# A change to a kernel

A Trainium2 kernel in raw Bass. Each change is traced through the code before it is run; then its result is given, and at the end why.

## The inputs

From the reference program:

~~~python
kernel_name = 'mk_flamingo_gated_d2_seqx_r8_8f09aa'
~~~

The reference program's inputs, by name, type and shape:

~~~text
x: float32 [1, 1024, 128]
ctx_768: float32 [1, 6404, 96]
mask_BxS_bf1: bool [1, 1024]
mask_BxS2_bf1: bool [1, 6404]
g_xattn: float32 [2]
g_ffn: float32 [2]
L0_xattn_Wq: float32 [128, 128]
L0_xattn_Wk: float32 [96, 128]
L0_xattn_Wv: float32 [96, 128]
L0_xattn_W_film_in: float32 [128, 256]
L0_xattn_b_film_in: float32 [256]
L0_xattn_W_film_out: float32 [128, 256]
L0_xattn_b_film_out: float32 [256]
L0_xattn_g_norm_in: float32 [128]
L0_xattn_b_norm_in: float32 [128]
L0_xattn_g_norm_out: float32 [128]
L0_xattn_b_norm_out: float32 [128]
L0_xattn_g_ffn: float32 [128]
L0_xattn_b_ffn: float32 [128]
L0_xattn_W1: float32 [128, 512]
L0_xattn_b1: float32 [512]
L0_xattn_W2: float32 [512, 128]
L0_xattn_b2: float32 [128]
L0_xattn_log_dt: float32 [128]
L0_xattn_A_re: float32 [128, 64]
L0_xattn_A_im: float32 [128, 64]
L0_xattn_C_re: float32 [128, 64]
L0_xattn_C_im: float32 [128, 64]
L0_xattn_D_skip: float32 [128]
L0_xattn_mod_gate: float32 []
L0_ffn_U1: float32 [128, 32]
L0_ffn_V1: float32 [32, 512]
L0_ffn_b1: float32 [512]
L0_ffn_U2: float32 [512, 32]
L0_ffn_V2: float32 [32, 128]
L0_ffn_b2: float32 [128]
L1_xattn_wq: float32 [128, 128]
L1_xattn_bq: float32 [128]
L1_xattn_wk: float32 [96, 128]
L1_xattn_bk: float32 [128]
L1_xattn_wv: float32 [96, 128]
L1_xattn_bv: float32 [128]
L1_xattn_wo: float32 [128, 128]
L1_xattn_bo: float32 [128]
L1_ffn_gate_w: float32 [128, 8]
L1_ffn_gate_b: float32 [8]
L1_ffn_w1: float32 [8, 128, 512]
L1_ffn_b1: float32 [8, 512]
L1_ffn_w2: float32 [8, 512, 128]
L1_ffn_b2: float32 [8, 128]
L1_ffn_ln_g: float32 [128]
L1_ffn_ln_b: float32 [128]
~~~

## The kernel

This version passes the check below. Parts that the changes do not touch are left out, as marked.

~~~python
import numpy as np
import concourse.bass as bass
from concourse import mybir
from contextlib import ExitStack
F32 = mybir.dt.float32
BF16 = mybir.dt.bfloat16
U8 = mybir.dt.uint8
U32 = mybir.dt.uint32
I32 = mybir.dt.int32
ALU = mybir.AluOpType
ACT = mybir.ActivationFunctionType
AX = mybir.AxisListType
P = 128
T = 1024
NT = T // P
TB = 512
NB = T // TB
D = 128
DC = 96
G = 6404
NG = -(-G // P)
GP = NG * P
GROUP = 512
NGROUP = -(-GP // GROUP)
H0, DH0, TOPK = 4, 32, 32
# ... lines 26 to 33 left out
PIECE = 128
NPIECE = G // PIECE
MASKED = -1.0e30
LOWEST = -3.0e38
# ... lines 38 to 41 left out
SPARE = []
def take_wait(eng, spare=SPARE):
    eng.sem_inc(spare[0], 1)
def take_part(eng, spare=SPARE):
    eng.sem_inc(spare[0], 1)
class Chain:
    def __init__(self, eng, sem):
        self.eng, self.sem, self.n, self.turn = eng, sem, 0, 0
    def __call__(self, ins, before_max=False):
        ins.then_inc(self.sem, 1)
        self.n += 1
        self.eng.wait_ge(self.sem, self.turn + self.n)
        if before_max:
            take_wait(self.eng)
# ... lines 56 to 63 left out
def program(nc, A, whole):
    stage_sems = {}
    stage = [0]
    def S(name):
        if name not in stage_sems:
            stage_sems[name] = nc.alloc_semaphore(name=f"{name}_{stage[0]}")
        return stage_sems[name]
    def next_stage():
        nc.clear_and_free_semaphores(list(stage_sems.values()))
# ... lines 73 to 77 left out
        ln_stats.n = 0
    def sb(ctx, name, shape, dt=F32):
        return ctx.enter_context(nc.sbuf_tensor(name, shape, dt))
    SPARE[:] = [whole.enter_context(nc.semaphore("spare"))]
    V, C, M, PL = nc.vector, nc.scalar, nc.tensor, nc.gpsimd
    dchain = Chain(V, S("dve_chain"))
    achain = Chain(C, S("act_chain"))
    pchain = Chain(PL, S("pool_chain"))
    chains = ((dchain, "dve_chain"), (achain, "act_chain"), (pchain, "pool_chain"))
# ... lines 87 to 96 stand in the diff
    kabs = sb(whole, "kabs", [P, NGROUP])
    kabs1 = sb(whole, "kabs1", [P, 1])
    quarter = sb(whole, "quarter", [P, 1])
    gt = sb(whole, "gt", [P, 4])
# ... lines 101 to 105 left out
    c_t = sb(whole, "c_t", [P, NT, D])
# ... lines 107 to 111 left out
    def ln_stats(src, ready, wait=True):
        for t in range(NT):
            V.bn_stats(stats[:, t, :], src[:, t, :]).then_inc(S("ln_stats"), 1)
        ln_stats.n += NT
        V.wait_ge(S("ln_stats"), ln_stats.n)
        for t in range(NT):
            last = V.bn_aggr(mv[:, t, :], stats[:, t, :])
            last.then_inc(S("ln_stats"), 1)
        ln_stats.n += NT
        V.wait_ge(S("ln_stats"), ln_stats.n)
        V.tensor_scalar(vare[:, :], mv[:, :, 1], LN_EPS, None, ALU.add).then_inc(ready, 1)
    ln_stats.n = 0
# ... lines 124 to 126 left out
    def ln_apply(dst, src, done, count, out_sem):
        V.wait_ge(done, count)
        dchain(V.reciprocal(rstd[:, :], sdev[:, :]))
        for t in range(NT):
            V.tensor_scalar(dst[:, t, :], src[:, t, :], mv[:, t, 0:1], rstd[:, t:t + 1],
                            ALU.subtract, ALU.mult).then_inc(out_sem, 1)
    def transpose_tiles(src, bank, done):
        for t in range(NT):
            last = M.transpose(ps[:, bank + t // 4, (t % 4) * P:(t % 4 + 1) * P], src[:, t, :], ident[:, :])
        last.then_inc(done, 1)
    taps = sb(whole, "taps", [P, NT, D])
# ... lines 138 to 147 stand in the diff
        wk1 = sb(b1, "wk1", [DC, P])
        wv = sb(b1, "wv", [DC, 2 * P])
        bk1 = sb(b1, "bk1", [P, 1])
        bv1 = sb(b1, "bv1", [P, P])
# ... lines 152 to 181 left out
        STORE_LAG = 3
# ... lines 183 to 186 left out
        with nc.Block() as block:
            @block.sync
            def _(sp):
                sp.dma_start(x_first[:, :, :], A["x"][0].rearrange("(n p) d -> p n d", p=P)).then_inc(S("x_in"), 16)
                sp.dma_start(ident[:, :], A["ident"]).then_inc(S("w_in"), 16)
# ... lines 192 to 201 left out
                def store(j):
                    wj = width(j)
                    sp.wait_ge(S("k1_h"), j + 1)
                    sp.wait_ge(S("k1_split"), j + 1)
                    sp.dma_start(k1_parts[:, :, j * GROUP:j * GROUP + wj].rearrange("l p g -> p l g"),
                                 kl1[:, j % 2, :, 0:wj]).then_inc(S(f"k1_out{j % 2}"), 16)
                    sp.wait_ge(S("v1_evac"), j + 1)
# ... lines 209 to 215 stand in the diff
                        sp.wait_ge(S("ctxT_ps"), i - NR + 1)
                    if i == NGROUP - 1:
                        sp.wait_ge(S("ctx_pad"), 1)
                        full = (G - i * GROUP) // P
# ... lines 220 to 222 left out
                        sp.dma_start(ctx_in[0:lastv, i % NR, full, :],
                                     A["ctx_768"][0, G - lastv:G, :]).then_inc(S(f"ctx_in{i % NR}"), 16)
                    else:
                        sp.dma_start(ctx_in[:, i % NR, :, :],
                                     A["ctx_768"][0, i * GROUP:(i + 1) * GROUP, :]
                                     .rearrange("(c p) d -> p c d", p=P)).then_inc(S(f"ctx_in{i % NR}"), 16)
# ... lines 229 to 234 stand in the diff
            @block.gpsimd
            def _(pool):
# ... lines 237 to 241 left out
                PL.memset(quarter[:, :], QUARTER).then_inc(S("quarter_ready"), 1)
                PL.memset(mask8[:, :], 0).then_inc(S("mask8_zero"), 1)
                pool.wait_ge(S("mask8_zero"), 1)
                PL.memset(v1g[:, :, :, :, DH1:VW], 1.0).then_inc(S("v1_ones"), 1)
                pool.wait_ge(S("v1_ones"), 1)
                PL.dma_start(bv1[:, :], A["L1_xattn_bv"].partition_broadcast(P)).then_inc(S("bv_in"), 16)
                PL.dma_start(bk1[:, :], A["L1_xattn_bk"].rearrange("(p a) -> p a", a=1)).then_inc(S("bk_in"), 16)
                pool.wait_ge(S("mask8_zero"), 1)
                full = G // NG
                PL.dma_start(mask8[0:full, :], A["mask_BxS2_bf1"][0, 0:full * NG].rearrange("(p c) -> p c", c=NG))\
                    .then_inc(S("mask_in"), 16)
                PL.dma_start(mask8[full:full + 1, 0:G - full * NG],
                             A["mask_BxS2_bf1"][0:1, full * NG:G]).then_inc(S("mask_in"), 16)
# ... lines 255 to 277 left out
            def _(act):
# ... lines 279 to 287 left out
                def s4_b_trig():
                    act.wait_ge(S("mag_ready"), 1)
                    C.activation(table_(mag), table_(mag), ACT.Exp).then_inc(S("mag_exp"), 1)
# ... lines 291 to 297 left out
                def s4_a_trig():
# ... lines 299 to 306 left out
                    C.activation(table_(mag), table_(mag), ACT.Exp).then_inc(S("mag_exp"), 1)
# ... lines 308 to 344 left out
            def _(dve):
# ... lines 346 to 433 left out
                    V.tensor_tensor(taps[0:1, 0, :], taps[0:1, 0, :], dskip[0:1, :], ALU.add).then_inc(S("taps_ready"), 1)
# ... lines 435 to 441 stand in the diff
                dchain(V.reduce_sum(opened[:, :], openf[:, :], AX.X))
                dve.wait_ge(S("bv_in"), 16)
                dve.wait_ge(S("v1_ones"), 1)
                for i in range(NGROUP):
                    w, r = width(i), i % 2
                    if i == NGROUP - 4:
                        dve.wait_ge(S("ctxT_ps"), NGROUP - NR)
                        V.memset(ctx_in[:, (NGROUP - 1) % NR, :, :], 0.0).then_inc(S("ctx_pad"), 1)
# ... lines 450 to 469 left out
            @block.tensor
# ... lines 471 to 477 stand in the diff
                last.then_inc(S("q_ps"), 1)
                def turn(i):
                    pe.wait_ge(S(f"ctx_in{i % NR}"), 16 * (i // NR + 1) + (16 if i == NGROUP - 1 else 0))
# ... lines 481 to 486 left out
                for i in range(NGROUP):
# ... lines 488 to 496 left out
                    if i >= 1:
                        pe.wait_ge(S("v0_evac"), i)
# ... lines 499 to 510 left out
                pe.wait_ge(S("v0_evac"), NGROUP)
                pe.wait_ge(S("v1_evac"), NGROUP)
                pe.wait_ge(S("k0_evac"), NGROUP)
                pe.wait_ge(S("k1_evac"), NGROUP)
# ... lines 515 to 521 left out
    NI = H0 * NT
    NBK = -(-GP // 512)
# ... lines 524 to 557 stand in the diff
        junk = sb(b2, "junk", [P, TOPK])
        hidden = sb(b2, "hidden", [P, NI])
        odd, odd2 = cand[:, 0, 0:NI], cand[:, 0, NI:2 * NI]
        odd1, miss = cand[:, 0, 2 * NI:2 * NI + 1], cand[0:1, 0, 2 * NI + 1:2 * NI + 2]
        BOTH_TABLE = "natural_log_exp_and_others"
        def group(g):
# ... lines 564 to 633 stand in the diff
                    g0, g1 = group(g)
                    if n >= SLOTS:
                        below = [c for c in range(NCH) if CUTS[c] < g1]
                        act.wait_ge(S("kept"), kept_by(n - SLOTS, min(below[-1], LOW - 1)))
# ... lines 638 to 667 stand in the diff
                    s = n % SLOTS
                    act.wait_ge(S("lowered"), n + 1)
                    C.activation(both[:, home(n), chunk(LOW)], both[:, home(n), chunk(LOW)], ACT.Exp, bias=shift[:, s:s + 1])\
                        .then_inc(S("exped_low"), 1)
                def queries(n):
                    t, h = divmod(n, H0)
                    if t:
# ... lines 675 to 727 stand in the diff
                def mask_chunk(n, c):
                    s = n % SLOTS
                    dve.wait_ge(S("exped"), kept_by(n, c))
# ... lines 731 to 737 stand in the diff
                    done = n * STEPS + k
                    if k == 0:
                        dve.wait_ge(S("maxed"), (n + 1) * NGRP)
                        V.max(cand[:, b, 0:FEW], cand[:, b, SHORT:LONG]).then_inc(S("picked"), 1)
                    elif k == STEPS:
                        dve.wait_ge(S("picked"), done)
                        V.reduce_max(top40[:, n, 39:40], cand[:, b, LONG - NPIECE:LONG], AX.X).then_inc(S("hid"), 1)
                    elif k % 2:
                        r = k // 2
                        dve.wait_ge(S("picked"), done)
                        if k == 1:
                            V.tensor_scalar(hidden[:, n:n + 1], cand[:, b, FEW - 1:FEW], 0.0, None, ALU.add)\
                                .then_inc(S("hid"), 1)
                        V.max(top40[:, n, 8 * r:8 * r + 8], short).then_inc(S("picked"), 1)
                    else:
                        r = k // 2 - 1
                        dve.wait_ge(S("picked"), done)
                        take_wait(dve)
# ... lines 756 to 765 stand in the diff
                        dve.wait_ge(S("evac"), n * NGRP + g + 1)
                    c0 = p * PIECE
                    c1 = G if G - c0 < 2 * PIECE else c0 + PIECE
                    eight = cand[:, n % 2, FEW:LONG].rearrange("p (r q) -> p r q", q=NPIECE)[:, :, p]
                    last = V.max(eight, srow[:, n % SLOTS, c0:c1])
                    if p == NPIECE - 1 or (p + 1) * PIECE == (g + 1) * GCOL:
                        last.then_inc(S("maxed"), 1)
                for n in range(NI):
                    if n >= 2:
                        dve.wait_ge(S("picked"), (n - 1) * STEPS)
                        dve.wait_ge(S("hid"), 2 * (n - 1))
                    for p in range(NPIECE):
                        maxes(n, p)
                        if n and p <= STEPS:
                            pick(n - 1, p)
# ... lines 781 to 789 stand in the diff
                dchain(V.tensor_tensor(odd, odd2, top40[:, :, TOPK], ALU.is_gt))
                dchain(V.tensor_tensor(odd2, top40[:, :, TOPK - 1], top40[:, :, TOPK], ALU.subtract))
                dchain(V.tensor_scalar(odd2, odd2, 2.0 ** -80, None, ALU.is_lt))
                dchain(V.tensor_tensor(odd, odd, odd2, ALU.add))
                dchain(V.tensor_tensor(odd2, top40[:, :, TOPK - 1], top40[:, :, TOPK - 1], ALU.mult))
                dchain(V.tensor_scalar(odd2, odd2, 2.0 ** 50, None, ALU.is_gt))
# ... lines 796 to 833 stand in the diff
            junk = sb(b3, "junkg", [P, TOPK])
            junk2 = sb(b3, "junk2", [P, D])
            exg, pg, pgT = (sb(b3, n, [P, 2, 512]) for n in ("exg", "pg", "pgT"))
# ... lines 837 to 842 left out
            with nc.Block() as block:
                @block.gpsimd
                def _(pool):
                    PL.memset(c_t[:, :, :], 0.0).then_inc(S("c_zero"), 1)
                    PL.memset(onesb[:, :], 1.0).then_inc(S("g_ones"), 1)
                    PL.memset(QZ[:, :, :], 0.0).then_inc(S("qz"), 1)
                    pool.wait_ge(S("qz"), 1)
                    for h in range(H0):
                        rows_ = slice(DH0 * h, DH0 * (h + 1))
                        PL.tensor_copy(QZ[rows_, h, :], Q0[rows_, 0:T]).then_inc(S("qz"), 1)
                        pool.wait_ge(S("qz"), h + 2)
                    with pool.Fori(0, NI) as i:
                        pool.wait_ge(S("g_added"), i + 1)
                        PL.tensor_copy(qg[:, :], QZ[:, :, :].rearrange("p h t -> p (h t)")[:, bass.ds(i * P, P)])\
                            .then_inc(S("g_q"), 1)
# ... lines 858 to 863 stand in the diff
                        j, w = e % NBK, bank_width(e % NBK)
                        pe.wait_ge(S("g_read"), i * 2 * NBK + e + 1)
                        M.matmul(ps[:, e % 2, 0:w], qg[:, :], K0[:, j * 512:j * 512 + w], start=True, stop=False)
                        M.matmul(ps[:, e % 2, 0:w], onesb[:, :], mrow[0:1, j * 512:j * 512 + w], start=False, stop=True)\
# ... lines 868 to 873 stand in the diff
                            pe.wait_ge(S("g_q"), i + 1)
# ... lines 875 to 892 left out
                def _(act):
                    act.sem_inc(S("g_read"), 2)
                    with act.Fori(0, NI) as i:
                        for j in range(NBK):
# ... lines 897 to 900 left out
                            C.copy(row[:, j * 512:j * 512 + w], ps[:, j % 2, 0:w]).then_inc(S("g_read"), 1)
                        act.wait_ge(S("g_max"), i + 1)
                        C.activation(junk[:, :], t40[:, :], ACT.Exp, bias=nmax[:, 0:1], accum_out=zsum[:, :]).then_inc(S("g_z"), 1)
# ... lines 904 to 911 left out
                def _(dve):
# ... lines 913 to 916 left out
                    with dve.Fori(0, H0) as h:
                        with dve.Fori(0, NT) as t:
# ... lines 919 to 927 left out
                            V.tensor_scalar(nmax[:, :], t40[:, 0:1], -1.0, None, ALU.mult).then_inc(S("g_max"), 1)
# ... lines 929 to 946 left out
                    dchain.looped(steps_, NI)
# ... lines 948 to 953 stand in the diff
    row6 = {n: sb(whole, "row6_" + n, [P, D]) for n in ("b2", "g_norm_out", "b_norm_out")}
    u1 = sb(whole, "u1", [P, RANK])
    v1w = sb(whole, "v1w", [RANK, HID])
# ... lines 957 to 987 left out
    with ExitStack() as b5:
# ... lines 989 to 1001 left out
        FX, FK0, FK1, IFR, IFN, IFI = 0, 2, 4, 6, 7, 8
# ... lines 1003 to 1008 stand in the diff
                sp.dma_start(bf[:, 0:2 * D], A["L0_xattn_b_film_in"].partition_broadcast(P)).then_inc(S("film_in"), 16)
# ... lines 1010 to 1082 left out
            def _(act):
# ... lines 1084 to 1088 left out
                C.activation(wf[:, :], wf[:, :], ACT.Identity, scale=mg[:, 0:1]).then_inc(S("film_w"), 1)
                C.activation(bf_[:, 1::2, :], bf_[:, 1::2, :], ACT.Identity, scale=mg[:, 0:1]).then_inc(S("film_b"), 1)
# ... lines 1091 to 1095 left out
                C.copy(cT5[:, :], flat(ps[:, 0:2, :])).then_inc(S("cT5_ready"), 1)
                ln_sqrt(1, S("ln_in_var"), S("ln_in_sd"))
                for part in range(2):
                    act.wait_ge(S("spec_k_ps"), part + 1)
                    C.copy(spec_k[:, part, :, :].rearrange("p b c -> p (b c)"), flat(ps[:, 0:2, :])).then_inc(S("spec_k_ready"), 1)
                for half in range(2):
                    act.wait_ge(S("spec_x_ps"), half + 1)
                    C.copy(spec_x[:, :, 4 * half:4 * half + 4, :].rearrange("p a b c -> p a (b c)"),
                           ps[:, 4 + 2 * half:6 + 2 * half, :]).then_inc(S("spec_x_ready"), 1)
# ... lines 1105 to 1115 stand in the diff
                w = lambda t: t[:, :, :]
                dchain(V.tensor_tensor(w(xf), w(xf), every_tile(rowsb["g_norm_in"]), ALU.mult))
# ... lines 1118 to 1154 left out
        with nc.Block() as block:
# ... lines 1156 to 1159 left out
            def _(act):
                act.wait_ge(S("xfT_ps"), 1)
                C.copy(wT[:, :], flat(ps[:, 0:2, :])).then_inc(S("wT_ready"), 1)
# ... lines 1163 to 1178 left out
    with ExitStack() as b6:
        hid = sb(b6, "hid", [P, NB, NF, TB])
        yo = sb(b6, "yo", [P, NT, D])
        with nc.Block() as block:
# ... lines 1183 to 1200 left out
            def _(act):
                C.activation(gt[:, :], gates[:, :], ACT.Tanh).then_inc(S("gt_ready"), 1)
                for u in range(NB * NF):
                    act.wait_ge(S("hid6_ps"), u + 1)
                    C.activation(hid[:, u // NF, u % NF, :], ps[:, u % NF, :], ACT.Gelu,
                                 bias=b1c[:, u % NF:u % NF + 1]).then_inc(S("hid6"), 1)
# ... lines 1207 to 1213 left out
                dchain(V.tensor_tensor(w(xt), w(xt), every_tile(row6["b2"]), ALU.add))
# ... lines 1215 to 1225 left out
    with ExitStack() as b7:
        lowT = sb(b7, "lowT", [RANK, T])
        lowT2 = sb(b7, "lowT2", [RANK, T])
        hid = sb(b7, "hid7", [P, NB, NF, TB])
# ... lines 1230 to 1236 left out
        with nc.Block() as block:
# ... lines 1238 to 1278 left out
            def _(act):
                act.wait_ge(S("low_ps"), 1)
                C.copy(lowT[:, :], flat(ps[0:RANK, 6:8, :])).then_inc(S("low_sb"), 1)
                for u in range(NB * NF):
                    act.wait_ge(S("hid7_ps"), u + 1)
                    C.activation(hid[:, u // NF, u % NF, :], ps[:, u % NF, :], ACT.Gelu_apprx_tanh,
                                 bias=b1c7[:, u % NF:u % NF + 1]).then_inc(S("hid7"), 1)
# ... lines 1286 to 1560 left out
    with ExitStack() as b10:
# ... lines 1562 to 1569 left out
        hid = sb(b10, "hidm", [P, 2, NF, TB])
# ... lines 1571 to 1574 left out
        with nc.Block() as block:
# ... lines 1576 to 1581 left out
            def _(pe):
# ... lines 1583 to 1585 left out
                def hidden(j):
# ... lines 1587 to 1713 left out
~~~

## The check

Each version is built for the chip and then run in the instruction-level simulator with its race detector on. The run must end, and the outputs must be finite and agree with the reference within bounds. A version can fail by a data race, a semaphore race, a deadlock, NaN or inf, wrong values, a read of memory that it has not written, or a refusal by the build. The simulator fills memory that was never written with NaN and refuses most reads of bytes that still belong to an earlier tile.

## Change 1, to the kernel above

~~~diff
--- before.py
+++ after.py
@@ -87,10 +87,11 @@
     ps = whole.enter_context(nc.psum_tensor("ps", [P, 8, 512], F32))
     k1_parts = nc.dram_tensor("k1_parts", [LEVELS, P, GP], BF16).ap()
     v1_rows = nc.dram_tensor("v1_rows", [P, NG, H1 * VW], F32).ap()
+    v0_rows = nc.dram_tensor("v0_rows", [P, NG, D], F32).ap()
+    xn_rows = nc.dram_tensor("xn_rows", [P, NT, D], F32).ap()
     ns_lines = nc.dram_tensor("ns_lines", [LEVELS, H1 * T], BF16).ap()
     mask_line = nc.dram_tensor("mask_line", [3, GP], BF16).ap()
     ident = sb(whole, "ident", [P, P])
-    xn = sb(whole, "xn", [P, NT, D])
     gates = sb(whole, "gates", [P, 4])
     ones = sb(whole, "ones", [P, 1])
     general = sb(whole, "general", [1, 2], I32)
@@ -138,10 +139,11 @@
     l0 = ExitStack()
     K0 = sb(l0, "K0", [P, GP])
     Q0 = sb(l0, "Q0", [P, T])
-    V0 = sb(l0, "V0", [P, NG, D])
     opened = sb(l0, "opened", [P, 1])
     with ExitStack() as b1:
         xnT = flat(c_t)
+        xn_first = sb(b1, "xn_first", [P, NT, D])
+        V0 = sb(b1, "V0", [P, NG, D])
         x_first = sb(b1, "x_first", [P, NT, D])
         wq0 = sb(b1, "wq0", [P, P])
         wk0 = sb(b1, "wk0", [DC, P])
@@ -209,7 +211,13 @@
                     sp.dma_start(v1_rows[:, 4 * j:4 * j + wj // P, :],
                                  v1g[:, j % 2, 0:wj // P, :, :].rearrange("p c h v -> p c (h v)"))\
                         .then_inc(S(f"v1_out{j % 2}"), 16)
+                    sp.wait_ge(S("v0_evac"), j + 1)
+                    sp.dma_start(v0_rows[:, 4 * j:4 * j + wj // P, :], V0[:, 4 * j:4 * j + wj // P, :])\
+                        .then_inc(S("v0_out"), 16)
                 for i in range(NGROUP):
+                    if i == STORE_LAG:
+                        sp.wait_ge(S("xn_ready"), NT)
+                        sp.dma_start(xn_rows, xn_first[:, :, :]).then_inc(S("xn_out"), 16)
                     if i >= STORE_LAG:
                         store(i - STORE_LAG)
                     if i >= NR:
@@ -229,6 +237,8 @@
                 for i in range(NGROUP - STORE_LAG, NGROUP):
                     store(i)
                 sp.wait_ge(S("mask_out"), 48)
+                sp.wait_ge(S("v0_out"), 16 * NGROUP)
+                sp.wait_ge(S("xn_out"), 16)
                 for r in range(2):
                     sp.wait_ge(S(f"k1_out{r}"), 16 * stores(NGROUP, r))
                     sp.wait_ge(S(f"v1_out{r}"), 16 * stores(NGROUP, r))
@@ -435,7 +445,7 @@
                 dchain(V.memset(ones[:, :], 1.0))
                 dve.wait_ge(S("x_in"), 16)
                 ln_stats(x_first, S("ln_var"))
-                ln_apply(xn, x_first, S("ln_sd"), 1, S("xn_ready"))
+                ln_apply(xn_first, x_first, S("ln_sd"), 1, S("xn_ready"))
                 s4_rates()
                 dve.wait_ge(S("mask_in"), 32)
                 dchain(V.tensor_copy(openf[:, :], mask8[:, :]))
@@ -471,7 +481,7 @@
             def _(pe):
                 pe.wait_ge(S("w_in"), 16 * 6)
                 pe.wait_ge(S("xn_ready"), NT)
-                transpose_tiles(xn, 0, S("xnT_ps"))
+                transpose_tiles(xn_first, 0, S("xnT_ps"))
                 pe.wait_ge(S("xnT_sb"), 1)
                 for b in range(NB):
                     last = M.matmul(ps[:, 2 + b, :], wq0[:, :], xnT[:, b * TB:(b + 1) * TB], start=True, stop=True)
@@ -524,34 +534,40 @@
     GBANK = 2
     GCOL = GBANK * 512
     NGRP = -(-G // GCOL)
+    RING = 3
     NTURN = -(-NG // 4)
     CH_OF = [2, 3, 3, 5]
     NCH = len(CH_OF)
     CUTS = [min(4 * P * sum(CH_OF[:c]), G) for c in range(NCH + 1)]
     LOW = NCH - 1
+    LAST = NI - 1
     SLOTS = 3
     STEEP = 2.0 ** 100
-    MASK_AFTER = {29: 0, 39: 1, 47: 2}
-    ADD_ORDER = [0, 3, 1, 2]
-    TURN_ORDER = [0, 1, 8, 9, 10, 11, 12, 2, 3, 4, 5, 6, 7]
+    MASK_AFTER = {41: 0, 45: 1, 49: 2}
     NEEDS = {j: c for c in range(NCH) for j in range(sum(CH_OF[:c]), sum(CH_OF[:c + 1]))}
-    TURNED_BY = {c: max(k for k in range(NTURN) if NEEDS[TURN_ORDER[k]] == c) + 1 for c in range(NCH)}
-    TURN_AT = {(1, 6): (0, 1), (2, 0): (2,), (2, 1): (3,), (2, 2): (4,), (2, 3): (5,), (2, 4): (6,), (2, 5): (7,),
-               (2, 6): (8,), (3, 0): (9,), (3, 1): (10,), (3, 2): (11,), (3, 3): (12,)}
-    SUMS_AT = (3, 5)
+    TURNED_BY = {c: sum(CH_OF[:c + 1]) for c in range(NCH)}
+    SPREAD = [3, 5, 7, 9, 11, 13, 15, 17, 19, 21, 23, 24, 25]
+    HURRIED = list(range(1, NTURN + 1))
+    MEAN_AT, VALUE_AT, SUMS_AT = {}, {}, {}
+    for u in range(NT - 1):
+        first = (H0 * (u + 1) + 2) * NGRP
+        for i in range(NTURN):
+            MEAN_AT[first + (SPREAD if u < NT - 2 else HURRIED)[i]] = (u, i)
+        if u < NT - 2:
+            SUMS_AT[first + SPREAD[-1] + 2] = u
     DEEP = 3
     FEW = 8
     SHORT = FEW + DEEP * NPIECE
     LONG = FEW + 8 * NPIECE
     with ExitStack() as b2:
         srow = sb(b2, "srow", [P, SLOTS, G])
-        both = sb(b2, "both", [P, 2, G])
+        both = sb(b2, "both", [P, 3, G])
         meanT = sb(b2, "meanT", [P, 2, 4 * P])
+        v0_ring = sb(b2, "v0_ring", [P, 2, 4, D])
         qst = sb(b2, "qst", [P, H0, P])
         cand = sb(b2, "cand", [P, 2, LONG])
         top40 = sb(b2, "top40", [P, NI, 40])
         nmax = sb(b2, "nmax", [P, SLOTS])
-        steep = sb(b2, "steep", [P, SLOTS])
         zsum = sb(b2, "zsum", [P, SLOTS])
         lnz = sb(b2, "lnz", [P, SLOTS])
         shift = sb(b2, "shift", [P, SLOTS])
@@ -564,70 +580,90 @@
             return g * GCOL, min((g + 1) * GCOL, G)
         def chunk(c):
             return slice(CUTS[c], CUTS[c + 1])
+        def mean_of(t):
+            return 1 + t % 2
         def home(n):
             t, h = divmod(n, H0)
-            return t % 2 if h == 0 else 1 - t % 2
+            return 0 if h else mean_of(t)
         PARTS = [1, 1, 1, 2]
         def added_by(n, c):
             t, h = divmod(n, H0)
             return (t * (H0 - 1) + h) * 16 * PARTS[c]
         def kept_by(n, c):
             return n * LOW + c + 1
+        STEPS = 10
+        def edge_by(n):
+            return n * STEPS + 8
+        def turn_bank(m):
+            return 6 if m < (NT - 1) * NTURN else 5 + m % 2
+        def home_free(eng, n, c):
+            t, h = divmod(n, H0)
+            if h == 0 and t >= 2:
+                eng.wait_ge(S("turned"), (t - 2) * NTURN + TURNED_BY[c])
+            elif h >= 2 or (h == 1 and t):
+                eng.wait_ge(S(f"added{c}"), added_by(n - 1 if h >= 2 else n - 2, c))
         with nc.Block() as block:
             @block.tensor
             def _(pe):
                 def scores(n, g):
                     t, h = divmod(n, H0)
                     k = n * NGRP + g
-                    if k >= 2:
-                        pe.wait_ge(S("evac"), k - 1)
+                    if k >= RING:
+                        pe.wait_ge(S("evac"), k - RING + 1)
                     pe.wait_ge(S("q_placed"), n + 1)
                     g0, g1 = group(g)
                     for b in range(-(-(g1 - g0) // 512)):
                         c0, c1 = g0 + b * 512, min(g0 + b * 512 + 512, g1)
-                        last = M.matmul(ps[:, GBANK * (k % 2) + b, 0:c1 - c0], qst[:, h, :], K0[:, c0:c1],
+                        last = M.matmul(ps[:, GBANK * (k % RING) + b, 0:c1 - c0], qst[:, h, :], K0[:, c0:c1],
                                         start=True, stop=True)
                     last.then_inc(S("scored"), 1)
-                def turn_group(u, i):
-                    j, m = TURN_ORDER[i], u * NTURN + i
-                    pe.wait_ge(S(f"added{NEEDS[j]}"), added_by(u * H0 + H0 - 1, NEEDS[j]))
-                    if m >= 2:
-                        pe.wait_ge(S("meanT_sb"), m - 1)
+                def turn_group(u, j):
+                    m = u * NTURN + j
+                    if u < NT - 1:
+                        pe.wait_ge(S(f"added{NEEDS[j]}"), added_by(u * H0 + H0 - 1, NEEDS[j]))
+                    else:
+                        pe.wait_ge(S("added_last"), NEEDS[j] + 1)
+                    if m >= 1:
+                        pe.wait_ge(S("meanT_sb"), m if u < NT - 1 or j == 0 else m - 1)
                     for c in range(4 * j, min(4 * j + 4, NG)):
                         w = min(P, G - c * P)
-                        last = M.transpose(ps[0:w, 4 + m % 2, (c % 4) * P:(c % 4 + 1) * P],
-                                           both[:, u % 2, c * P:c * P + w], ident[:, :])
+                        last = M.transpose(ps[0:w, turn_bank(m), (c % 4) * P:(c % 4 + 1) * P],
+                                           both[:, mean_of(u), c * P:c * P + w], ident[:, :])
                     last.then_inc(S("turned"), 1)
-                def value_group(u, i):
-                    j, m = TURN_ORDER[i], u * NTURN + i
+                def value_group(u, j):
+                    m = u * NTURN + j
                     pe.wait_ge(S("meanT_sb"), m + 1)
-                    if i == 0 and u >= 2:
-                        pe.wait_ge(S("c_read"), u - 1)
+                    pe.wait_ge(S(f"v0_in{m % 2}"), 16 * (m // 2 + 1))
+                    if j == 0 and u >= 1:
+                        pe.wait_ge(S("c_read"), u)
                     for c in range(4 * j, min(4 * j + 4, NG)):
                         w = min(P, G - c * P)
-                        last = M.matmul(ps[:, 6 + u % 2, 0:D], meanT[0:w, m % 2, (c % 4) * P:(c % 4 + 1) * P],
-                                        V0[0:w, c, :], start=i == 0 and c == 4 * j,
-                                        stop=i == NTURN - 1 and c == min(4 * j + 4, NG) - 1)
+                        last = M.matmul(ps[:, 7, 0:D], meanT[0:w, m % 2, (c % 4) * P:(c % 4 + 1) * P],
+                                        v0_ring[0:w, m % 2, c % 4, :], start=c == 0, stop=c == NG - 1)
                     last.then_inc(S("summed"), 1)
-                def mean_group(u, i):
-                    turn_group(u, i)
-                    if i > 0:
-                        value_group(u, i - 1)
-                    if i == NTURN - 1:
-                        value_group(u, i)
+                def mean_step(k):
+                    if k - 1 in MEAN_AT and MEAN_AT[k - 1][1] == NTURN - 1:
+                        value_group(*MEAN_AT[k - 1])
+                    if k in MEAN_AT:
+                        u, j = MEAN_AT[k]
+                        turn_group(u, j)
+                        if j > 0:
+                            value_group(u, j - 1)
                 for n in range(NI):
-                    t, h = divmod(n, H0)
                     for g in range(NGRP):
                         scores(n, g)
-                        if t:
-                            for i in TURN_AT.get((h, g), ()):
-                                mean_group(t - 1, i)
-                for i in range(NTURN):
-                    mean_group(NT - 1, i)
-                pe.wait_ge(S("c_read"), NT)
+                        mean_step(n * NGRP + g)
+                if NI * NGRP - 1 in MEAN_AT:
+                    value_group(*MEAN_AT[NI * NGRP - 1])
+                pe.wait_ge(S("evac"), NI * NGRP)
+                for j in range(NTURN):
+                    turn_group(NT - 1, j)
+                    if j > 0:
+                        value_group(NT - 1, j - 1)
+                value_group(NT - 1, NTURN - 1)
                 pe.wait_ge(S("odd_ready"), 1)
-                M.matmul(ps[0:1, 7, 0:1], odd1, ones[:, :], start=True, stop=True)
-                M.matmul(ps[0:1, 7, 1:2], opened[:, :], ones[:, :], start=True, stop=True).then_inc(S("odd_ps"), 1)
+                M.matmul(ps[0:1, 0, 0:1], odd1, ones[:, :], start=True, stop=True)
+                M.matmul(ps[0:1, 0, 1:2], opened[:, :], ones[:, :], start=True, stop=True).then_inc(S("odd_ps"), 1)
             @block.scalar
             def _(act):
                 def evac(n, g):
@@ -638,30 +674,20 @@
                         if below[-1] == LOW:
                             act.wait_ge(S("lowered"), n - SLOTS + 1)
                     act.wait_ge(S("scored"), n * NGRP + g + 1)
-                    b = GBANK * ((n * NGRP + g) % 2)
+                    b = GBANK * ((n * NGRP + g) % RING)
                     C.copy(srow[:, n % SLOTS, g0:g1], ps[:, b:b + GBANK, :].rearrange("p a b -> p (a b)")[:, 0:g1 - g0])\
                         .then_inc(S("evac"), 1)
-                def home_free(n, c):
-                    t, h = divmod(n, H0)
-                    if h == 1 and t:
-                        act.wait_ge(S("turned"), (t - 1) * NTURN + TURNED_BY[c])
-                    elif h >= 2 or (h == 0 and t):
-                        act.wait_ge(S(f"added{c}"), added_by(n - 1, c))
-                def penalty(n):
-                    s = n % SLOTS
-                    home_free(n, LOW)
-                    act.wait_ge(S("edge_ready"), 2 * n + 2)
-                    C.activation(both[:, home(n), chunk(LOW)], srow[:, s, chunk(LOW)], ACT.Relu, scale=-STEEP,
-                                 bias=steep[:, s:s + 1]).then_inc(S("penalty"), 1)
                 def exp_shift(n):
                     k = n % SLOTS
                     s = slice(k, k + 1)
+                    act.wait_ge(S("nmax_ready"), n + 1)
+                    act.wait_ge(S("picked"), edge_by(n))
                     achain(C.activation(junk[:, :], top40[:, n, 0:TOPK], ACT.Exp, bias=nmax[:, s], accum_out=zsum[:, s]))
                     achain(C.activation(lnz[:, s], zsum[:, s], ACT.Ln, scale=float(H0)))
                     achain(C.activation(shift[:, s], lnz[:, s], ACT.Identity, scale=-1.0, bias=nmax[:, s]))
                 def exps(n, c):
                     s = n % SLOTS
-                    home_free(n, c)
+                    home_free(act, n, c)
                     C.activation(both[:, home(n), chunk(c)], srow[:, s, chunk(c)], ACT.Exp, bias=shift[:, s:s + 1])\
                         .then_inc(S("exped"), 1)
                 def exp_lowered(n):
@@ -675,53 +701,55 @@
                         act.wait_ge(S("scored"), (n - H0 + 1) * NGRP)
                     rows_ = slice(DH0 * h, DH0 * (h + 1))
                     C.copy(qst[rows_, h, :], Q0[rows_, t * P:(t + 1) * P]).then_inc(S("q_placed"), 1)
-                def mean_copy(u, i):
-                    j, m = TURN_ORDER[i], u * NTURN + i
+                def mean_copy(u, j):
+                    m = u * NTURN + j
                     act.wait_ge(S("turned"), m + 1)
                     if m >= 2:
                         act.wait_ge(S("summed"), m - 1)
                     n = min(4, NG - 4 * j) * P
                     if j == NTURN - 1:
                         full, part = n - P, G - (NG - 1) * P
-                        C.copy(meanT[:, m % 2, 0:full], ps[:, 4 + m % 2, 0:full]).then_inc(S("meanT_full"), 1)
+                        C.copy(meanT[:, m % 2, 0:full], ps[:, turn_bank(m), 0:full]).then_inc(S("meanT_full"), 1)
                         act.wait_ge(S("meanT_full"), u + 1)
-                        C.copy(meanT[0:part, m % 2, full:n], ps[0:part, 4 + m % 2, full:n]).then_inc(S("meanT_sb"), 1)
+                        C.copy(meanT[0:part, m % 2, full:n], ps[0:part, turn_bank(m), full:n]).then_inc(S("meanT_sb"), 1)
                     else:
-                        C.copy(meanT[:, m % 2, 0:n], ps[:, 4 + m % 2, 0:n]).then_inc(S("meanT_sb"), 1)
+                        C.copy(meanT[:, m % 2, 0:n], ps[:, turn_bank(m), 0:n]).then_inc(S("meanT_sb"), 1)
                 def sums_copy(u):
                     act.wait_ge(S("summed"), (u + 1) * NTURN)
-                    C.copy(c_t[:, u, :], ps[:, 6 + u % 2, 0:D]).then_inc(S("c_read"), 1)
+                    C.copy(c_t[:, u, :], ps[:, 7, 0:D]).then_inc(S("c_read"), 1)
                 C.preload_act_table_set(BOTH_TABLE)
                 act.wait_ge(S("qst_zero"), 1)
                 for n in range(H0):
                     queries(n)
-                for n in range(NI + 2):
-                    t, h = divmod(n, H0)
+                for n in range(LAST + 2):
                     older = n - 2 if n >= 2 else None
                     for g in range(NGRP):
+                        k = n * NGRP + g
                         if n < NI:
                             evac(n, g)
                         if older is not None:
                             if g == 2:
-                                penalty(older)
-                            if g == 3:
                                 exp_shift(older)
                                 exps(older, 0)
+                            if g == 3:
+                                exps(older, 1)
                             if g == 4:
-                                exps(older, 1)
-                            if g == 5:
                                 exps(older, 2)
                             if g == 6:
                                 exp_lowered(older)
-                        if t and n < NI:
-                            for i in TURN_AT.get((h, g), ()):
-                                mean_copy(t - 1, i)
-                            if (h, g) == SUMS_AT:
-                                sums_copy(t - 1)
+                        if n < NI:
+                            if k in MEAN_AT:
+                                mean_copy(*MEAN_AT[k])
+                            if k in SUMS_AT:
+                                sums_copy(SUMS_AT[k])
                     if n + H0 < NI:
                         queries(n + H0)
-                for i in range(NTURN):
-                    mean_copy(NT - 1, i)
+                sums_copy(NT - 2)
+                exp_shift(LAST)
+                for c in range(NCH):
+                    exps(LAST, c)
+                for j in range(NTURN):
+                    mean_copy(NT - 1, j)
                 sums_copy(NT - 1)
             @block.vector
             def _(dve):
@@ -731,7 +759,6 @@
                     V.scalar_tensor_tensor(both[:, home(n), chunk(c)], srow[:, s, chunk(c)],
                                            top40[:, n, TOPK - 1:TOPK], both[:, home(n), chunk(c)],
                                            ALU.is_ge, ALU.mult).then_inc(S("kept"), 1)
-                STEPS = 10
                 def pick(n, k):
                     s, b = n % SLOTS, n % 2
                     short = cand[:, b, 0:SHORT]
@@ -756,10 +783,7 @@
                         V.match_replace(short, top40[:, n, 8 * r:8 * r + 8], short, LOWEST).then_inc(S("picked"), 1)
                         if r == 0:
                             V.tensor_scalar(nmax[:, s:s + 1], top40[:, n, 0:1], -1.0, None, ALU.mult)\
-                                .then_inc(S("edge_ready"), 1)
-                        if r == 3:
-                            V.tensor_scalar(steep[:, s:s + 1], top40[:, n, TOPK - 1:TOPK], STEEP, None, ALU.mult)\
-                                .then_inc(S("edge_ready"), 1)
+                                .then_inc(S("nmax_ready"), 1)
                 def maxes(n, p):
                     g = p * PIECE // GCOL
                     if p * PIECE == g * GCOL:
@@ -781,9 +805,13 @@
                         if n and p in MASK_AFTER:
                             mask_chunk(n - 1, MASK_AFTER[p])
                 for k in range(STEPS + 1):
-                    pick(NI - 1, k)
-                for c in range(LOW):
-                    mask_chunk(NI - 1, c)
+                    pick(LAST, k)
+                for c in range(NCH):
+                    mask_chunk(LAST, c)
+                    dve.wait_ge(S("kept"), kept_by(LAST, c))
+                    dve.wait_ge(S(f"added{c}"), added_by(LAST - 1, c))
+                    V.tensor_tensor(both[:, mean_of(NT - 1), chunk(c)], both[:, mean_of(NT - 1), chunk(c)],
+                                    both[:, 0, chunk(c)], ALU.add).then_inc(S("added_last"), 1)
                 dve.wait_ge(S("hid"), 2 * NI)
                 dve.wait_ge(S("picked"), NI * STEPS)
                 dchain(V.tensor_tensor(odd2, hidden[:, :], top40[:, :, 39], ALU.max))
@@ -796,38 +824,55 @@
                 dchain(V.tensor_tensor(odd, odd, odd2, ALU.add))
                 V.reduce_max(odd1, odd, AX.X).then_inc(S("odd_ready"), 1)
                 dve.wait_ge(S("odd_ps"), 1)
-                dchain(V.tensor_scalar(miss, ps[0:1, 7, 1:2], -1.0, float(G), ALU.mult, ALU.add))
-                dchain(V.tensor_tensor(miss, miss, ps[0:1, 7, 0:1], ALU.add))
+                dchain(V.tensor_scalar(miss, ps[0:1, 0, 1:2], -1.0, float(G), ALU.mult, ALU.add))
+                dchain(V.tensor_tensor(miss, miss, ps[0:1, 0, 0:1], ALU.add))
                 dchain(V.tensor_copy(general[0:1, 0:1], miss))
             @block.gpsimd
             def _(pool):
+                def lower(n):
+                    mine, scores_ = both[:, home(n), chunk(LOW)], srow[:, n % SLOTS, chunk(LOW)]
+                    pool.wait_ge(S("picked"), edge_by(n))
+                    home_free(pool, n, LOW)
+                    PL.tensor_scalar(mine, scores_, top40[:, n, TOPK - 1:TOPK], STEEP, ALU.is_lt, ALU.mult)\
+                        .then_inc(S("penalty"), 1)
+                    pool.wait_ge(S("penalty"), n + 1)
+                    PL.tensor_tensor(mine, scores_, mine, ALU.subtract).then_inc(S("lowered"), 1)
+                def add(n, c):
+                    t, h = divmod(n, H0)
+                    if h == 0:
+                        return
+                    if c == LOW:
+                        pool.wait_ge(S("exped_low"), n + 1)
+                    else:
+                        pool.wait_ge(S("kept"), kept_by(n, c))
+                    if h > 1:
+                        pool.wait_ge(S(f"added{c}"), added_by(n - 1, c))
+                    step = (CUTS[c + 1] - CUTS[c]) // PARTS[c]
+                    for c0 in range(CUTS[c], CUTS[c + 1], step):
+                        PL.dma_start(both[:, mean_of(t), c0:c0 + step], both[:, 0, c0:c0 + step],
+                                     accum_op=ALU.add).then_inc(S(f"added{c}"), 16)
                 PL.memset(qst[:, :, :], 0.0).then_inc(S("qst_zero"), 1)
-                for n in range(NI):
-                    t, h = divmod(n, H0)
-                    mine = both[:, home(n), chunk(LOW)]
-                    pool.wait_ge(S("penalty"), n + 1)
-                    PL.tensor_tensor(mine, srow[:, n % SLOTS, chunk(LOW)], mine, ALU.subtract).then_inc(S("lowered"), 1)
-                    if h == 0:
-                        continue
-                    for c in ADD_ORDER:
-                        if c == LOW:
-                            pool.wait_ge(S("exped_low"), n + 1)
-                        else:
-                            pool.wait_ge(S("kept"), kept_by(n, c))
-                        if h > 1:
-                            pool.wait_ge(S(f"added{c}"), added_by(n - 1, c))
-                        step = (CUTS[c + 1] - CUTS[c]) // PARTS[c]
-                        for c0 in range(CUTS[c], CUTS[c + 1], step):
-                            PL.dma_start(both[:, t % 2, c0:c0 + step], both[:, 1 - t % 2, c0:c0 + step],
-                                         accum_op=ALU.add).then_inc(S(f"added{c}"), 16)
+                for n in range(LAST):
+                    lower(n)
+                    if n:
+                        add(n - 1, LOW)
+                    for c in range(LOW):
+                        add(n, c)
+                add(LAST - 1, LOW)
             @block.sync
             def _(sp):
-                take_part(sp)
+                for m in range(NT * NTURN):
+                    j = m % NTURN
+                    if m >= 2:
+                        sp.wait_ge(S("summed"), m - 1)
+                    w = min(4, NG - 4 * j)
+                    sp.dma_start(v0_ring[:, m % 2, 0:w, :], v0_rows[:, 4 * j:4 * j + w, :]).then_inc(S(f"v0_in{m % 2}"), 16)
     next_stage()
     l0_general = nc.values_load(general[0:1, 0:1], min_val=0, max_val=G + P)
     with nc.If(l0_general > 0):
         with ExitStack() as b3:
             row = sb(b3, "row", [P, GP])
+            V0 = sb(b3, "V0g", [P, NG, D])
             t40 = sb(b3, "t40", [P, TOPK])
             nmax = sb(b3, "nmaxg", [P, 1])
             zsum, zinv = sb(b3, "zsumg", [P, 1]), sb(b3, "zinvg", [P, 1])
@@ -858,6 +903,7 @@
                 @block.sync
                 def _(sp):
                     sp.dma_start(mrow[0:1, :], mask_line[0:1, :]).then_inc(S("g_mask"), 16)
+                    sp.dma_start(V0[:, :, :], v0_rows).then_inc(S("g_v0"), 16)
                 @block.tensor
                 def _(pe):
                     def scores(h, i, e):
@@ -868,6 +914,7 @@
                             .then_inc(S("g_scored"), 1)
                     pe.wait_ge(S("g_ones"), 1)
                     pe.wait_ge(S("g_mask"), 16)
+                    pe.wait_ge(S("g_v0"), 16)
                     with pe.Fori(0, H0) as h:
                         with pe.Fori(0, NT) as t:
                             i = h * NT + t
@@ -948,6 +995,7 @@
     next_stage()
     l0.close()
     NF = HID // P
+    xn = sb(whole, "xn", [P, NT, D])
     w1 = sb(whole, "w1", [P, HID])
     w2 = sb(whole, "w2", [P, NF, D])
     b1c = sb(whole, "b1c", [P, NF])
@@ -1003,6 +1051,7 @@
         with nc.Block() as block:
             @block.sync
             def _(sp):
+                sp.dma_start(xn[:, :, :], xn_rows).then_inc(S("xn_in"), 16)
                 sp.dma_start(mask_t8[:, :], A["mask_BxS_bf1"].rearrange("o (n p) -> p (o n)", p=P),
                              allow_slow_non_contiguous=True).then_inc(S("mask_t_in"), 16)
                 sp.dma_start(mg[:, :], A["L0_xattn_mod_gate"].partition_broadcast(P)).then_inc(S("film_in"), 16)
@@ -1105,11 +1154,12 @@
                 ln_sqrt(1, S("ln_f_var"), S("ln_f_sd"))
             @block.vector
             def _(dve):
-                ln_stats(xn, S("ln_in_var"))
                 dve.wait_ge(S("mask_t_in"), 16)
                 dchain(V.tensor_copy(mask_t[:, :], mask_t8[:, :]))
                 for t in range(NT):
                     V.tensor_scalar(c_t[:, t, :], c_t[:, t, :], mask_t[:, t:t + 1], None, ALU.mult).then_inc(S("cm_ready"), 1)
+                dve.wait_ge(S("xn_in"), 16)
+                ln_stats(xn, S("ln_in_var"))
                 ln_apply(xf, xn, S("ln_in_sd"), 1, S("xl_ready"))
                 dve.wait_ge(S("xl_ready"), NT)
                 dve.wait_ge(S("norm_in"), 32)
~~~

### Trace

1. The diff, in order.
- DRAM `v0_rows` and `xn_rows` are added; the whole-kernel `xn` is dropped.
- `V0` moves from `l0` to `b1`, next to a new `xn_first`.
- The b1 sync queue stores V0 groups (`v0_out`) and xn (`xn_out`), then waits for both. DVE and PE use `xn_first`.
- b2 constants: `RING = 3`, `MASK_AFTER`, natural turn order, `MEAN_AT`, `SUMS_AT`, `LAST`.
- b2 buffers: `both` grows to 3 slots, `v0_ring` is new, `steep` goes.
- `home` and `home_free` are rewritten; `mean_of`, `edge_by` and `turn_bank` are new.
- PE: score banks 0-5, turns in bank 6 (5/6 at the end), sums in bank 7, odd count in bank 0.
- ACT: the penalty goes; the last query block is handled apart.
- DVE: `edge_ready` becomes `nmax_ready`; the last block's masks and adds move here.
- GpSimd: new `lower` and `add`, in a new order. SP: the V0 ring loads.
- b3 loads `V0g`; after it `xn` is allocated and reloaded (`xn_in`).

2. Constants: G=6404, NG=51, NGROUP=13, NGRP=7, NTURN=13, NI=32, LAST=31, LOW=3, CUTS=0,1024,2560,4096,6404. Is there room? In b2 the change removes V0 (26112 B), xn (4096 B) and `steep` (12 B), and adds 25616 B to `both` plus 4096 B of `v0_ring`. The net is 508 B less per partition. It closes.

3. b1 stores. `sp.wait_ge(S("v0_evac"), j + 1)` precedes store j. `sp.wait_ge(S("xn_ready"), NT)` sits at i=3, and `xn_ready` comes from DVE before its group loop, needing x rather than later ctx groups. The end waits 16*13 and 16 cover every DMA before the stage ends. The V0 evacuation itself is left out, so whether it fills all 128 rows of column 50 is not settled here.

4. Score ring. `pe.wait_ge(S("evac"), k - RING + 1)`: at k=3 evac>=1, so banks 0-1 are free; at k=223 evac>=221, so copy 220 is done. This closes on that line.

5. Turns and sums. u=0: first=42, turns at 45..67, sums at 69. u=5: first=182, turns at 185..207, sums at 209. u=6: first=210, turns at 211..223, and the value of j=12 follows the loop. Bank 6 is reused after `meanT_sb >= m`. At u=7, m=92 takes bank 5 after `evac >= 224`, and m=93 takes bank 6 after meanT_sb>=92, so copy 91 is done. Bank 7 is guarded by `c_read >= u`. Bank 0 for the odd count follows the same evac wait. No PSUM collision shows.

6. V0 ring. Load m waits `summed >= m-1`, so value group m-2 has left slot m%2. PE waits 16*(m//2+1) on a semaphore of that slot alone. One semaphore per in-flight slot is what the Trainium skill's DMA page asks for. It closes.

7. Picks. Steps k=0..9 each increment `picked` once, so `edge_by(n)=10n+8` means k=0..7 are done; k=7 is r=3 and writes top40 columns 24..31. The threshold at column 31 is ready for `lower`. `nmax_ready` comes once per n at k=2. Both close.

8. Which buffer does each block use? `home(n)` is 0 for h=1,2,3 and `mean_of(t)` for h=0. So block n=1 and block n=2 share slot 0 of `both`, and block 2 must not overwrite it before block 1 is added into slot 1. `home_free` guards this: `elif h >= 2 or (h == 1 and t)` then `eng.wait_ge(S(f"added{c}"), added_by(n - 1 if h >= 2 else n - 2, c))`. The wait protects the bytes; the question is whether each engine can meet it.

9. ACT first. exps(2,0) waits `added0 >= added_by(1,0) = 16`. That is add(1,0), issued by GpSimd in its iteration n=1 once kept(1,0) holds. ACT calls exps(1,0) in its loop n=3 and exps(2,0) in loop n=4, so chunks 0-2 can progress.

10. GpSimd by hand, in program order:
`lower(n)` / `if n: add(n - 1, LOW)` / `for c in range(LOW): add(n, c)`.
- n=0: lower(0) waits picked>=8; home_free has h=0, t=0, so no wait. Penalty 1, lowered 1. add(0,c) returns at h==0.
- n=1: lower(1) waits picked>=18; home_free has h=1, t=0, so no wait. lowered=2. add(0,LOW) returns at once. add(1,0), add(1,1), add(1,2) raise added0, added1 and added2 to 16 each.
- n=2: lower(2) waits picked>=28, then `home_free(pool, n, LOW)`. With h=2 it is a wait for added3 >= added_by(1,3) = (0*3+1)*16*2 = 32.

11. Who raises added3? `S(f"added{c}")` with c=3 is incremented only by the `PL.dma_start` in `add(n, LOW)`. Calls so far: add(0,LOW), which returned with no DMA. add(1,LOW) is the next call in iteration n=2, after lower(2) returns. No other printed queue increments `added3`; DVE's final add uses `added_last`. So GpSimd stands at added3>=32 with added3=0, and the two DMAs that would bring 32 stand behind that wait in its own stream.

12. Could the queue get past the wait? It is a plain `pool.wait_ge` in GpSimd's stream, and the Trainium skill's DMA page says a semaphore wait happens on the issuing sequencer before dispatch. The add's DMAs are issued later from that sequencer, so they cannot start. Earlier traffic cannot help either, since added3 has received nothing.

13. Spread of the stall. `lowered` stays at 2. ACT's exp_lowered(2) needs lowered>=3, and so does evac(5,g) once g1 exceeds 4096, since `act.wait_ge(S("lowered"), n - SLOTS + 1)` is 3 at n=5. ACT stops, PE's ring fills, and DVE waits for evac. Does anything before lower(2) break the circle? Its `picked` wait of 28 can be met by DVE in its n=3 pass, so the queue does arrive at the impossible wait.

14. Remaining places. LAST: exps(31,c) brings `exped` to 93+4=97, equal to kept_by(31,3); `added_last` reaches 4 for turns j=8..12. These counts agree but are never reached. For `PL.tensor_scalar` with `is_lt` and `mult`, all operands are SBUF and fp32, so GpSimd's bar from PSUM is not touched; the Trainium skill does not say more on those operations there. In b5, `dve.wait_ge(S("xn_in"), 16)` precedes ln_stats on the reloaded xn, and b3's PE waits `g_v0`.

15. Weighing. The unseen V0 evacuation is only a possibility, and no race was found in the printed lines. The GpSimd self-wait at n=2 is certain on every schedule: lower(2) requires add(1,LOW), which the same queue issues afterwards. The forecast is a deadlock in the b2 block, with `added3` stuck at 0 against a wait for 32.

Verdict before the run: it deadlocks (chance of passing: 3 in 100).

### Result

The version deadlocked.

~~~text
DeadlockException: Deadlock detected!
simulate(): machine quiescent with 20 timeline(s) still parked — deadlock:
  core 0 I-1424: parked on SemWait { wait: SyncWait { sync_type: semaphore, id: 161, ant_name: Some("evac_0"), wait_mode: sem_ge_imm, wait_value: Some(36), wait_reg: None }, receive_overhead_ns: 12 }
  core 0 I-3529: parked on SemWait { wait: SyncWait { sync_type: semaphore, id: 179, ant_name: Some("lowered_0"), wait_mode: sem_ge_imm, wait_value: Some(3), wait_reg: None }, receive_overhead_ns: 8 }
  core 0 I-5444: parked on SemWait { wait: SyncWait { sync_type: semaphore, id: 178, ant_name: Some("exped_0"), wait_mode: sem_ge_imm, wait_value: Some(10), wait_reg: None }, receive_overhead_ns: 7 }
[cut]
~~~

## Trying a fix

Steps 10 to 12 found it. The message fits: PE's `evac` 36 is k=38, `lowered` 3 is exp_lowered(2), and `exped` 10 is mask_chunk(3, 0). The cut part hides GpSimd's own wait. With `home_free`'s wait left in lower(n) and the adds on GpSimd, the repair must issue add(n - 1, LOW) before lower(n).

~~~diff
--- before.py
+++ after.py
@@ -854,7 +854,7 @@
                 PL.memset(qst[:, :, :], 0.0).then_inc(S("qst_zero"), 1)
                 for n in range(LAST):
-                    lower(n)
                     if n:
                         add(n - 1, LOW)
+                    lower(n)
                     for c in range(LOW):
                         add(n, c)
~~~

At n=2, add(1, LOW) needs `exped_low` 2, which follows lower(1), so `added3` can reach 32 before lower(2) waits for it. The other waits of `home_free` name blocks already issued. At the end add(30, LOW) brings 23 adds, the count DVE's last add expects. No buffer or count changes. The risk is a race or wrong value later in b2, b3 or b5, which the stall kept from running. Chance of passing: 80 in 100.

The patched version passed the check.

The pass confirms that this swap alone cures the deadlock, and that no later fault in b2, b3 or b5 trips this check; the patched version was not run on a chip. b3 runs only where `l0_general > 0`, and nothing printed shows that the check's inputs enter it, so the pass may say nothing of b3. Only h=2 and h=3 need the swap. At h=0 it gives up a possible overlap: `lower(4)` now stands behind `exped_low` 4, which its own `home_free` does not ask for. "must issue" is therefore true only for h >= 2, and there only with `home_free`'s wait left in `lower(n)`.

## Why change 1 failed

A wait that an engine can meet only through its own later instructions is never met. This follows from the code, with the Trainium skill's DMA page: a semaphore wait is met on the issuing sequencer before dispatch. A chip would hang likewise (not run).

Before the change, ACT's `penalty` held the wait for the low chunk's adds, and GpSimd issued all adds of block n before it turned to block n+1.

The trace in hindsight. Steps 10 and 11 decided it. Two phrases are false. Step 1 says that the last block's masks move to DVE, but DVE already made those of chunks 0 to 2; only the low chunk's mask and the adds are new there. The other is step 13's "DVE waits for evac". DVE stands in its n=4 pass at p=41, group 5, which needs evac 34 of the 35 made; it waits for exped in `mask_chunk(3, 0)`. The patched version's pass speaks, in the simulator only, for the V0 evacuation, which step 3 left open on omitted lines. The closings for the last block in step 14 were not reached in the failing run; the patched version ran through them and passed.

To carry over. When a wait moves to another engine's stream, or the order within a stream changes, check whether the increments it needs are issued later in that same stream, and walk the first iteration in which the wait is not skipped.
